# A change to a kernel

A Trainium2 kernel in raw Bass. Each change is traced through the code before it is run; then its result is given, and at the end why.

## The inputs

The reference program's inputs, by name, type and shape:

~~~text
L0_attn_hidden_states: float32 [4, 2048, 256]
L0_attn_Wq: float32 [256, 256]
L0_attn_bq: float32 [256]
L0_attn_Wk: float32 [256, 256]
L0_attn_bk: float32 [256]
L0_attn_Wv: float32 [256, 256]
L0_attn_bv: float32 [256]
L0_attn_Wproj: float32 [16, 256]
L0_attn_log_bandwidth: float32 [16]
L0_ffn_gate_w: float32 [256, 64]
L0_ffn_shared_gate_w: float32 [256, 1]
L0_ffn_shared_gate_up_w: float32 [256, 1024]
L0_ffn_shared_down_w: float32 [512, 256]
L0_ffn_expert_gate_up_w: float32 [64, 256, 256]
L0_ffn_expert_down_w: float32 [64, 128, 256]
~~~

## The kernel

This version passes the check below. Parts that the changes do not touch are left out, as marked.

~~~python
import concourse.bass as bass
from concourse import mybir
from contextlib import ExitStack
fp32 = mybir.dt.float32
u32 = mybir.dt.uint32
i32 = mybir.dt.int32
ALU = mybir.AluOpType
ACT = mybir.ActivationFunctionType
AX = mybir.AxisListType
NB, NT, C, H, D = 4, 2048, 256, 16, 16
KB = NT // 128
NE, CAP, TOPK = 64, 128, 8
NI, NS = 128, 512
TOK = NB * NT
NTILE = TOK // 128
NZB = 5
NCH = 3
NTB = 8
RATE = 1.0
VW = KB * C + 16
class Stream:
    def __init__(self, eng, sem):
        self.eng, self.sem, self.n, self.reached = eng, sem, 0, {}
    def wait(self, *after):
        for t in after:
            if t is not None and t[1] > self.reached.get(id(t[0]), 0):
                self.eng.wait_ge(t[0], t[1])
                self.reached[id(t[0])] = t[1]
    def op(self, fn, *after, inc=True):
        self.wait(*after)
        ins = fn(self.eng)
        if inc:
            ins.then_inc(self.sem, 1)
            self.n += 1
        return (self.sem, self.n)
    def transfer(self, line, fn, *after):
        self.wait(*after)
        fn(self.eng).then_inc(line.sem, 16)
        line.n += 16
        return (line.sem, line.n)
    def dma(self, line, out, in_, *after):
        return self.transfer(line, lambda e: e.dma_start(out, in_), *after)
    def last(self):
        return (self.sem, self.n)
class Line:
    def __init__(self, sem):
        self.sem, self.n = sem, 0
    def done(self):
        return (self.sem, self.n) if self.n else None
def view(a, offset, dims):
    return bass.AP(a.tensor, a.offset + offset, [list(a.ap[0])] + [list(d) for d in dims])
def build(nc, x, WqT, bq, WkT, bk, WvT, bv, WpT, lbw, gates_w, sgu_w, sdn_w, egu_w, edn_w, out):
    with ExitStack() as ctx:
        def sb(name, shape, dt=fp32):
            return ctx.enter_context(nc.sbuf_tensor(name, shape, dt))
        def dram(name, shape):
            return nc.dram_tensor(name, shape, fp32, kind="Internal").ap()
        def line(name):
            return Line(ctx.enter_context(nc.semaphore(name)))
        PE = Stream(nc.tensor, ctx.enter_context(nc.semaphore("s_pe")))
        AC = Stream(nc.scalar, ctx.enter_context(nc.semaphore("s_act")))
        DV = Stream(nc.vector, ctx.enter_context(nc.semaphore("s_dve")))
        PL = Stream(nc.gpsimd, ctx.enter_context(nc.semaphore("s_pool")))
        SP = Stream(nc.sync, ctx.enter_context(nc.semaphore("s_sp")))
        ZQ = dram("zq_rows", (NB, H, H, 128))
        XH = dram("h_rows", (TOK + 128, C + NE))
        X1 = dram("x1_rows", (TOK, C))
        Y = [dram(f"y_rows{i}", (TOK + 128, C)) for i in range(NCH)]
        CUM = dram("cum_rows", (NE, NTILE, 128))
        BASE = dram("base_row", (1, NE * NTILE))
        TB = sb("TB", [128, NTB * NT])
        ZB = sb("ZB", [128, NZB * NT])
        V = [sb(f"V{i}", [128, VW]) for i in range(2)]
        ctxn = sb("ctxn", [128, KB, C])
        scr = sb("scr", [128, 4096])
        BD = sb("BD", [128, 16, 128])
        wq_sb = sb("wq_sb", [128, 2, C])
        wk_sb = sb("wk_sb", [128, 2, C])
        wv_sb = sb("wv_sb", [128, 2, C])
        wg_sb = sb("wg_sb", [128, 2, NE + 1])
        wsgu = sb("wsgu", [128, 2, 2 * NS])
        wsdn = sb("wsdn", [128, 4, C])
# ... lines 83 to 87 left out
        bt = sb("bt", [128, 3, H])
        sB = sb("sB", [128, H])
        nzk = [sb(f"nzk{i}", [128, C]) for i in range(2)]
        mhalf = sb("mhalf", [128, 4])
        st6 = [sb(f"st6{i}", [128, 4, 6]) for i in range(4)]
        mv = [sb(f"mv{i}", [128, 4, 2]) for i in range(4)]
        ve = [sb(f"ve{i}", [128, 4]) for i in range(4)]
        rs = [sb(f"rs{i}", [128, 4]) for i in range(4)]
        zero = sb("zero", [128, 320])
        Lg = sb("Lg", [128, KB, NE + 1])
        sg = sb("sg", [128, KB])
        carry = sb("carry", [NE, 1])
        bs = sb("bs", [NE, NTILE])
        scol = sb("scol", [128, 1])
        scoli = sb("scoli", [128, 1], i32)
        ps = [ctx.enter_context(nc.psum_tensor(f"ps{i}", [128, 512], fp32)) for i in range(8)]
        bank_free = [None] * 8
        xT_v = x.rearrange("b (k i p) c -> b k p i c", p=128, i=4)
        X1v = X1.rearrange("(n i p) c -> n p i c", p=128, i=4)
        XHv = XH[0:TOK, :].rearrange("(n i p) c -> n p i c", p=128, i=4)
        Yv = [y_[0:TOK, :].rearrange("(n i p) c -> n p i c", p=128, i=4) for y_ in Y]
        outv = out.rearrange("b (k i p) c -> (b k) p i c", p=128, i=4)
        l_w = line("l_w")
        l_zero = line("l_zero")
        l_sgu = line("l_sgu")
        for dst, src in ((wq_sb, WqT), (wk_sb, WkT), (wv_sb, WvT)):
            SP.dma(l_w, dst[:, :, :], src.rearrange("(k p) n -> p k n", p=128))
        for dst, src in ((bqc, bq), (bkc, bk)):
            SP.dma(l_w, dst[:, :], src)
        SP.dma(l_w, bvb[:, :], bass.AP(bv.tensor, bv.offset, [[0, 128], [1, C]]))
        SP.dma(l_w, bb[:, :], bass.AP(lbw.tensor, lbw.offset, [[0, 128], [1, H]]))
        bd0 = PL.op(lambda e: e.memset(BD[:, :, :], 0.0))
        w_ready = None
        for h in range(8):
            w_ready = SP.dma(l_w, BD[16 * h:16 * h + 16, :, 16 * h:16 * h + 16], WpT, bd0)
        SP.dma(l_sgu, wg_sb[:, :, :], gates_w.rearrange("(k p) n -> p k n", p=128))
        SP.dma(l_sgu, wsgu[:, :, :], sgu_w.rearrange("(k p) n -> p k n", p=128))
        wf_ready = SP.dma(l_sgu, wsdn[:, :, :], sdn_w.rearrange("(k p) n -> p k n", p=128))
        i0 = PL.op(lambda e: e.memset(ident[:, :], 0.0))
        id_ready = PL.op(lambda e: e.affine_select(out=ident[:, :], in_=ident[:, :], compare_op=ALU.not_equal,
                                                   fill=1.0, base=0, pattern=[[-1, 128]], channel_multiplier=1), i0)
        mh_ready = PL.op(lambda e: e.memset(mhalf[:, :], -0.5))
        io = PL.op(lambda e: e.iota(scoli[:, :], pattern=[[0, 1]], base=0, channel_multiplier=1))
        s_ready = PL.op(lambda e: e.tensor_copy(scol[:, :], scoli[:, :]), io)
        carry_tok = [DV.op(lambda e: e.memset(carry[:, :], 0.0))]
        for i in range(2):
            v_pad = DV.op(lambda e, i=i: e.memset(V[i][:, KB * C:VW], 0.0))
        z_ready = DV.op(lambda e: e.memset(zero[:, :], 0.0))
        SP.dma(l_zero, XH[TOK:TOK + 128, :], zero[:, 0:C + NE], z_ready)
        zero_sent = SP.dma(l_zero, Y[0][TOK:TOK + 128, :], zero[:, 0:C])
        t = AC.op(lambda e: e.activation(bt[:, 0, :], bb[:, :], ACT.Abs), w_ready)
        t = AC.op(lambda e: e.activation(bt[:, 1, :], bt[:, 0, :], ACT.Exp, scale=-1.0), t)
        t = AC.op(lambda e: e.activation(bt[:, 2, :], bt[:, 1, :], ACT.Ln, bias=1.0), t)
        t1 = DV.op(lambda e: e.tensor_scalar(bt[:, 0, :], bb[:, :], 0.0, None, ALU.max), t)
        t2 = DV.op(lambda e: e.tensor_tensor(bt[:, 1, :], bt[:, 0, :], bt[:, 2, :], ALU.add), t1)
        b_ready = DV.op(lambda e: e.tensor_scalar(bb[:, :], bt[:, 1, :], 1e-4, None, ALU.add), t2)
        t3 = DV.op(lambda e: e.tensor_scalar(bt[:, 0, :], bb[:, :], -float(NT), None, ALU.mult), b_ready)
        sB_ready = DV.op(lambda e: e.reciprocal(sB[:, :], bt[:, 0, :]), t3)
        def take(bank, *after):
            return [bank_free[bank], *after]
        free_banks = [0, 1, 2, 3, 4, 5, 6]
        credit = [1e9]
        def unit(fill, evac, delay=3, ready=None, cost=2):
            while not free_banks or credit[0] <= 0 or (ready and not ready()):
                yield
            credit[0] -= cost
            k = free_banks.pop(0)
            p = fill(k)
            for _ in range(delay):
                yield
            bank_free[k] = evac(k, p)
            free_banks.append(k)
        def together(*gens):
            live = list(gens)
            while True:
                for g in list(live):
                    try:
                        next(g)
                    except StopIteration:
                        live.remove(g)
                if not live:
                    return
                yield
        ln_free = [None] * 4
        def rstd(s, ap4, *after):
            for i in range(4):
                a = DV.op(lambda e: e.bn_stats(st6[s][:, i, :], ap4(i)), *after, ln_free[s], inc=(i == 3))
            for i in range(4):
                m = DV.op(lambda e: e.bn_aggr(mv[s][:, i, :], st6[s][:, i, :]), a, inc=(i == 3))
            p = PL.op(lambda e: e.tensor_scalar(ve[s][:, :], view(mv[s][:, 0, 1:2], 0, [[2, 4]]), 1e-5, None,
                                                ALU.add), m)
            return PL.op(lambda e: e.tensor_tensor(rs[s][:, :], ve[s][:, :], mhalf[:, 0:4], ALU.pow), p, mh_ready)
        def normalize(s, dst4, src4, *ready):
            for i in range(4):
                n = DV.op(lambda e: e.tensor_scalar(dst4(i), src4(i), mv[s][:, i, 0:1], rs[s][:, i:i + 1],
                                                    ALU.subtract, ALU.mult), *ready, inc=(i == 3))
            ln_free[s] = n
            return n
        def move(on_dve, dst, src, *after):
            if on_dve:
                return DV.op(lambda e: e.tensor_copy(dst, src), *after)
            return AC.op(lambda e: e.activation(dst, src, ACT.Copy), *after)
        def flip(k, c, src4, *ready):
            for i in range(4):
                p = PE.op(lambda e: e.transpose(ps[k][:, 128 * i:128 * i + 128],
                                                src4(i)[:, 128 * c:128 * c + 128], ident[:, :]),
                          *take(k, *ready, id_ready), inc=(i == 3))
            return p
# ... lines 196 to 200 left out
        def front_gen(b):
# ... lines 202 to 204 left out
            if b:
                xg = [view(S0, 0, [[256, 4], [1, 256]])] * 4
                hT = [view(S0, 1024, [[512, 2], [1, 512]])] * 4
                QK = [view(S0, 2048, [[512, 4], [1, 512]])] * 4
            else:
                xg = [ctxn[:, 4 * i:4 * i + 4, :] for i in range(4)]
                hT = [view(T0, 1024 * i, [[512, 2], [1, 512]]) for i in range(4)]
                QK = [view(T0, 4096 + 2048 * i, [[512, 4], [1, 512]]) for i in range(4)]
# ... lines 213 to 216 left out
            def fetch(blk, *after):
                SP.dma(l_x[blk], xg[blk], xT_v[b, blk], *phase, *after)
                fetched[0] = blk + 1
            def turned(blk, c):
                def fill(k):
                    p = flip(k, c, lambda i: xg[blk][:, i, :], st["n", blk])
                    if b and c == 1 and blk < 3:
                        fetch(blk + 1, p)
                    return p
                def evac(k, p):
                    st["hT"][blk, c] = move(b or c == 0, hT[blk][:, c, :], ps[k][:, :], p, *st["hT_free"], *phase)
                    return st["hT"][blk, c]
                return unit(fill, evac, ready=lambda: not b or not blk or used[blk - 1] == 6, cost=0.5)
            def products(k, blk, todo):
                for out_, lhs, rhs, c, last in todo:
                    p = PE.op(lambda e: e.matmul(out_, lhs, rhs, start=(c == 0), stop=(c == 1)),
                              *take(k, st["hT"][blk, 0], st["hT"][blk, 1], w_ready), inc=last)
                if b:
                    st["hT_free"] = [p]
                used[blk] += 1
                return p
            def values(blk, pair):
                def fill(k):
                    return products(k, blk, [
                        (ps[k][:, 256 * i:256 * i + 256],
                         hT[blk][:, c, 256 * pair + 128 * i:256 * pair + 128 * i + 128], wv_sb[:, c, :], c,
                         i == 1 and c == 1) for i in range(2) for c in range(2)])
                def evac(k, p):
                    o = (4 * blk + 2 * pair) * C
                    st["v"] = DV.op(lambda e: e.tensor_tensor(
                        view(V[par][:, o:o + 1], 0, [[256, 2], [1, 256]]),
                        view(ps[k][:, 0:1], 0, [[256, 2], [1, 256]]),
                        view(bvb[:, 0:1], 0, [[0, 2], [1, 256]]), ALU.add), p, V_free[par], v_pad)
                    return st["v"]
                return unit(fill, evac)
            def project(blk, j):
                (w, bias), m = ((wq_sb, bqc), (wk_sb, bkc))[j // 2], j % 2
                def fill(k):
                    return products(k, blk, [(ps[k][:, :], w[:, c, 128 * m:128 * m + 128], hT[blk][:, c, :], c,
                                              c == 1) for c in range(2)])
                def evac(k, p):
                    dst = QK[blk][:, j, :]
                    after = (p, *st["qk_free"], *phase)
                    if b or j % 2:
                        q = DV.op(lambda e: e.tensor_scalar(dst, ps[k][:, :], bias[:, m:m + 1], None, ALU.add),
                                  *after)
                    else:
                        q = AC.op(lambda e: e.activation(dst, ps[k][:, :], ACT.Identity, bias=bias[:, m:m + 1]),
                                  *after)
                    st["qk"][blk, j] = q
                    return q
                return unit(fill, evac, ready=lambda: not b or mixed[0] == blk)
            def mix(blk):
                def fill(k):
                    for tt in range(16):
                        p = PE.op(lambda e: e.matmul(
                            ps[k][:, 0:128], BD[:, tt, :], view(QK[blk][:, 0, 0:1], tt, [[512, 4], [16, 32]]),
                            start=(tt == 0), stop=(tt == 15)),
                            *take(k, *[st["qk"][blk, j] for j in range(4)], w_ready), inc=(tt == 15))
                    if b:
                        st["qk_free"] = [p]
                    mixed[0] += 1
                    return p
                def evac(k, p):
                    st["z"] = DV.op(lambda e: e.tensor_copy(
                        Zs[:, :, 32 * blk:32 * blk + 32], view(ps[k][:, 0:1], 0, [[32, 4], [1, 32]])), p, *phase)
                    return st["z"]
# ... lines 284 to 310 left out
            for m in range(2):
                dst = bass.AP(ZQ.tensor, ZQ[b].offset + m * 8 * H * 128, [[128, 128], [1, 128]])
                zq = SP.dma(l_zq, dst, Zs[:, m, :], st["z"])
            def fill(k):
                for m in range(2):
                    p = PE.op(lambda e: e.transpose(ps[k][:, 128 * m:128 * m + 128], Zs[:, 2 + m, :],
                                                    ident[:, :]), *take(k, st["z"]), inc=(m == 1))
                return p
            def evac(k, p):
                st["nz"] = DV.op(lambda e: e.tensor_scalar(nzk[par][:, :], ps[k][:, 0:256], -1.0, None, ALU.mult),
                                 p, V_free[par])
                return st["nz"]
# ... lines 323 to 330 left out
        l_sx = [line(f"l_sx{i}") for i in range(4)]
        l_sh = [line(f"l_sh{i}") for i in range(4)]
        l_w2 = [line(f"l_w2{i}") for i in range(4)]
        l_y = line("l_y")
        l_cum = [line(f"l_cum{i}") for i in range(4)]
        ctxn_free = [None]
        def all_of(lines):
            return [l.done() for l in lines]
        class Room:
# ... lines 340 to 390 left out
        def turn_h(blk, c, room, phase, ready):
            def fill(k):
                p = flip(k, c, lambda i: room.h[blk][:, i, :], ready)
                room.h_free[0] = p
                room.flipped += 1
                return p
            def evac(k, p):
                room.hT_tok[blk, c] = move(not room.tail or c == 0, room.hT[blk][:, c, :], ps[k][:, :], p,
                                           *room.hT_free, *phase)
                return room.hT_tok[blk, c]
            return unit(fill, evac, cost=0.5)
        def post_logits(blk, room, phase):
            yield from together(*[turn_h(blk, c, room, phase, room.h_tok[blk]) for c in range(2)])
            def fill(k):
                for i in range(4):
                    for c in range(2):
                        p = PE.op(lambda e: e.matmul(
                            ps[k][:, 65 * i:65 * i + 65], room.hT[blk][:, c, 128 * i:128 * i + 128], wg_sb[:, c, :],
                            start=(c == 0), stop=(c == 1)),
                            *take(k, room.hT_tok[blk, 0], room.hT_tok[blk, 1], wf_ready),
                            inc=(i == 3 and c == 1))
                room.hT_free = [p]
                return p
            def evac(k, p):
                room.lg = DV.op(lambda e: e.tensor_copy(
                    Lg[:, 4 * blk:4 * blk + 4, :], view(ps[k][:, 0:1], 0, [[65, 4], [1, 65]])), p, *phase)
                return room.lg
            yield from unit(fill, evac)
        def post_route(b, blk, room, phase):
            base, o = room.r[blk]
            R4 = view(base, o, [[64, 4], [1, 64]])
            M4 = view(base, o + 256, [[64, 4], [1, 64]])
            E4 = view(base, o + 512, [[65, 4], [1, 65]])
            W4 = R4
            mx = view(base, o + 772, [[8, 4], [1, 8]])
            sm = view(base, o + 804, [[1, 4]])
            sg4 = view(base, o + 808, [[1, 4]])
            b64 = scr[0:NE, 0:1] if not room.tail else TB[0:NE, 0:1]
            cm = view(b64, o + 812, [[1, 512]])
            L4 = Lg[:, 4 * blk:4 * blk + 4, 0:NE]
            prev = (blk - 2) % 4
            free = [*phase] if room.tail else [*phase, room.r_free[prev], l_w2[prev].done(), l_cum[prev].done()]
            for i in range(4):
                a = DV.op(lambda e: e.max(mx[:, i, :], Lg[:, 4 * blk + i, 0:NE]), room.lg, *free, inc=(i == 3))
            yield
            for i in range(4):
                a2 = DV.op(lambda e: e.match_replace(
                    out=R4[:, i, :], in_to_replace=mx[:, i, :], in_values=Lg[:, 4 * blk + i, 0:NE],
                    imm_value=-3.0e38), a, inc=(i == 3))
            yield
            d = DV.op(lambda e: e.tensor_tensor(E4[:, :, 0:64], L4, view(mx, 0, [[8, 4], [0, 64]]), ALU.subtract), a)
            d = DV.op(lambda e: e.tensor_scalar(E4[:, :, 64:65], Lg[:, 4 * blk:4 * blk + 4, 64:65],
                                                -1.0, None, ALU.mult))
            mk = DV.op(lambda e: e.tensor_tensor(M4, R4, L4, ALU.not_equal), a2)
            yield
            ex = AC.op(lambda e: e.activation(E4, E4, ACT.Exp), d)
            def fill(k):
                for i in range(4):
                    pt = PE.op(lambda e: e.transpose(ps[k][0:NE, 128 * i:128 * i + 128], M4[:, i, :], ident[:, :]),
                               *take(k, mk), inc=(i == 3))
                return pt
            def evac(k, pt):
                sc = DV.op(lambda e: e.tensor_tensor_scan(
                    cm, ps[k][0:NE, :], view(zero[0:NE, 0:1], 0, [[0, 512]]), carry[:, :],
                    ALU.add, ALU.add), pt, z_ready, carry_tok[0])
                carry_tok[0] = DV.op(lambda e: e.tensor_copy(carry[:, :], cm[:, 511:512]), sc)
                cb = DV.op(lambda e: e.tensor_copy(bs[:, 16 * b + 4 * blk:16 * b + 4 * blk + 4],
                                                   view(cm, 127, [[128, 4]])))
                SP.dma(l_cum[blk], CUM[:, 16 * b + 4 * blk:16 * b + 4 * blk + 4, :].rearrange("e i t -> e (i t)"),
                       cm, cb)
                return sc
            yield from unit(fill, evac, ready=lambda: room.routed == blk, cost=0.5)
            room.routed = blk + 1
            yield
            a = PL.op(lambda e: e.tensor_tensor(W4, E4[:, :, 0:64], M4, ALU.mult), ex, mk)
            yield
            a = DV.op(lambda e: e.tensor_reduce(sm, W4, AX.X, ALU.add), a)
            a = DV.op(lambda e: e.reciprocal(sm, sm), a)
            g = DV.op(lambda e: e.tensor_scalar(sg4, E4[:, :, 64], 1.0, None, ALU.add))
            room.sg = DV.op(lambda e: e.reciprocal(sg[:, 4 * blk:4 * blk + 4], sg4), g)
            yield
            wn = PL.op(lambda e: e.tensor_tensor(W4, W4, view(sm, 0, [[1, 4], [0, 64]]), ALU.mult), a)
            SP.dma(l_w2[blk], XHv[4 * b + blk][:, :, C:C + NE], W4, wn)
            room.r_free[blk] = room.sg
            yield
        def post_shared(b, room, phase):
            act = room.act
            st = {"act_free": None, "s1": {}, "down": []}
            def fetch_h(blk):
                return SP.dma(l_h, room.h[blk], XHv[4 * b + blk][:, :, 0:C], *all_of(l_sh), l_y.done(),
                              room.h_free[0])
            def gate_up(blk, m, up):
                o = NS * up + 128 * m
                def fill(k):
                    for c in range(2):
                        p = PE.op(lambda e: e.matmul(
                            ps[k][:, :], wsgu[:, c, o:o + 128], room.hT[blk][:, c, :], start=(c == 0), stop=(c == 1)),
                            *take(k, room.hT_tok[blk, 0], room.hT_tok[blk, 1], wf_ready), inc=(c == 1))
                    room.hT_free = [p]
                    return p
                def evac(k, p):
                    if up:
                        st["s2"] = DV.op(lambda e: e.tensor_tensor(act[:, m, :], act[:, m, :], ps[k][:, :], ALU.mult),
                                         p, st["s1"][blk, m])
                        return st["s2"]
                    st["s1"][blk, m] = AC.op(lambda e: e.activation(act[:, m, :], ps[k][:, :], ACT.Silu), p,
                                             st["act_free"], *phase)
                    return st["s1"][blk, m]
                return unit(fill, evac, 4 if up else 3)
            def down(blk, pair):
                def fill(k):
                    for i in range(2):
                        ti = 2 * pair + i
                        for m in range(4):
                            p = PE.op(lambda e: e.matmul(
                                ps[k][:, 256 * i:256 * i + 256], act[:, m, 128 * ti:128 * ti + 128],
                                wsdn[:, m, :], start=(m == 0), stop=(m == 3)), *take(k, st["s2"]),
                                inc=(i == 1 and m == 3))
                    st["act_free"] = p
                    return p
                def evac(k, p):
                    for i in range(2):
                        ti = 2 * pair + i
                        ya = DV.op(lambda e: e.tensor_scalar(
                            room.y[:, ti, :], ps[k][:, 256 * i:256 * i + 256],
                            sg[:, 4 * blk + ti:4 * blk + ti + 1], None, ALU.mult), p, room.sg,
                            l_y.done(), l_h.done(), room.h_free[0], *phase, inc=(i == 1))
                    if pair:
                        SP.dma(l_y, Yv[0][4 * b + blk], room.y, ya)
                    return ya
                return unit(fill, evac, cost=4)
            if not room.tail:
                h_ready = fetch_h(0)
                for _ in range(3):
                    yield
            for blk in range(4):
                turn = [] if room.tail else [turn_h(blk, c, room, phase, h_ready) for c in range(2)]
                yield from together(*turn, *st["down"])
                if not room.tail and blk < 3:
                    h_ready = fetch_h(blk + 1)
                yield from together(*[gate_up(blk, m, up) for m in range(4) for up in range(2)])
                st["down"] = [down(blk, 0), down(blk, 1)]
            yield from together(*st["down"])
# ... lines 534 to 549 left out
        l_zy = line("l_zy")
# ... lines 551 to 554 left out
        def load_zb(n):
            b, g = heads[n]
            s = n % NZB
            src = bass.AP(ZQ.tensor, ZQ[b].offset + g * 128, [[0, 128], [H * 128, H], [1, 128]])
            zb_tok[n] = SP.dma(l_zb[s], ZB[:, s * NT:(s + 1) * NT].rearrange("p (h u) -> p h u", u=128), src,
                               zb_free[s], front[b][0])
        def zero_gen():
            for n in range(NTILE // 4):
                for c in range(1, NCH):
                    SP.dma(l_zy, Yv[c][n], view(zero[:, 0:1], 0, [[0, 4], [1, 256]]), z_ready)
                yield
                yield
        def run(gen, steps):
            for _ in range(steps):
                try:
                    next(gen)
                except StopIteration:
                    return
        def chain(*gens):
            for g in gens:
                yield from g
        ctx_tok = [None]
        tcount = [0]
        def next_tile():
            tb = tcount[0] % NTB
            tcount[0] += 1
            return tb, TB[:, tb * NT:(tb + 1) * NT]
# ... lines 582 to 597 left out
        def attention(b, bg):
# ... lines 599 to 602 left out
            for q in range(4):
# ... lines 604 to 607 left out
                for kb in range(KB):
                    ts = []
                    for j in range(4):
# ... lines 611 to 626 left out
                        m = DV.op(lambda e: e.tensor_scalar(T, T, bb[:, g:g + 1], bb[:, g:g + 1],
                                                            ALU.min, ALU.subtract), a, b_ready)
                        ts.append((T, m, tb))
                    if kb == KB - 1:
                        cb_, cT = next_tile()
                    for nn in range(4):
                        for j in range(4):
                            T, m, tb = ts[j]
                            o = kb * C + (4 * q + j) * D
                            p = PE.op(lambda e: e.matmul(
                                ps[nn][32 * j:32 * j + 32, :], V[par][:, o:o + 32],
                                T[:, 512 * nn:512 * nn + 512], start=(kb == 0), stop=(kb == KB - 1)),
                                m, v_done, bank_free[nn], inc=(j == 3))
                        if kb == KB - 1:
                            c = DV.op(lambda e: e.tensor_copy(
                                cT[:, 512 * nn:512 * nn + 512], ps[nn][:, :]), p, tb_free[cb_])
                            bank_free[nn] = c
                    for _, _, tb in ts:
                        tb_free[tb] = p
                qg = quad_out(q, cb_, cT, c)
            V_free[par] = p
            run(qg, 1000)
            credit[0] = 1e9
            left = sum(1 for _ in bg)
            print("left", b, left)
        run(front_gen(0), 100000)
        free_banks[:] = [4, 5, 6]
        tb_free[:] = [PE.last()] * NTB
        for b in range(NB):
            gens = []
            if b:
                gens.append(post_gen(b - 1, ctx_tok[0]))
            if b + 1 < NB:
                gens.append(front_gen(b + 1))
            if b == 0:
                gens.append(zero_gen())
            attention(b, chain(*gens))
        room = Room(True)
        phase = [*scr_free, PE.last(), AC.last(), DV.last()]
        b = NB - 1
        free_banks[:] = [0, 1, 2, 3, 4, 5, 6]
        run(together(*[post_rows(b, blk, room, phase, ctx_tok[0]) for blk in range(4)]), 1000)
        run(together(*[post_logits(blk, room, phase) for blk in range(4)]), 1000)
        run(together(*[post_route(b, blk, room, phase) for blk in range(4)]), 1000)
        free_banks[:] = [4, 5, 6]
        shared = post_shared(b, room, [*phase, *all_of(l_sx), DV.last()])
        l_bs = line("l_bs")
        l_bb = line("l_bb")
        BB = ZB[:, 0:NE * NTILE]
        MB = ZB[:, NE * NTILE:2 * NE * NTILE]
        Z0 = ctxn[:, 0, 0:1]
        tau, tac, off, tok, e64, over, fi = [view(Z0, NE * i, [[1, NE]]) for i in range(7)]
        idx1 = view(Z0, NE * 7, [[1, NE]]).bitcast(i32)
        idx2 = view(Z0, NE * 8, [[1, NE]]).bitcast(i32)
        e64i = view(Z0, NE * 9, [[1, NE]]).bitcast(i32)
        t = SP.dma(l_bs, BASE.rearrange("a (e i) -> (a e) i", i=NTILE), bs[:, :], DV.last())
        t = SP.dma(l_bb, BB, bass.AP(BASE.tensor, BASE.offset, [[0, 128], [1, NE * NTILE]]), t, AC.last())
        a = PL.op(lambda e: e.iota(e64i, pattern=[[NTILE, NE]], base=0, channel_multiplier=0), ctxn_free[0],
                  DV.last())
        a = PL.op(lambda e: e.tensor_copy(e64, e64i), a)
        m = DV.op(lambda e: e.tensor_scalar(MB, BB, scol[:, 0:1], None, ALU.is_le), t, s_ready, ctxn_free[0])
        m = DV.op(lambda e: e.tensor_reduce(tau, view(MB, 0, [[NTILE, NE], [1, NTILE]]), AX.X, ALU.add), m)
        m2 = DV.op(lambda e: e.tensor_scalar(tac, tau, float(NTILE - 1), None, ALU.min), m)
        m3 = DV.op(lambda e: e.tensor_scalar(over, tau, float(NTILE) - 0.5, scol[:, 0:1], ALU.is_gt, ALU.mult))
        m4 = DV.op(lambda e: e.tensor_tensor(fi, tac, e64, ALU.add), m2, a)
        i1 = DV.op(lambda e: e.tensor_copy(idx1, fi), m4)
        m5 = DV.op(lambda e: e.tensor_scalar(tac, tac, 128.0, None, ALU.mult), m4)
        GN = 8
        G0 = V[0][:, 0:1]
        GR = [view(G0, 0, [[128, GN], [1, 128]]), view(G0, 1024, [[128, GN], [1, 128]])]
        GC = view(G0, 2048, [[128, GN], [1, 128]])
        cum_rows = CUM.rearrange("e i t -> (e i) t")
        l_g = [line("l_g0"), line("l_g1")]
        idx_ready = {}
        g_state = {"gc": [None, None], "r": None, "gt": {}}
        def gather_slots(grp):
            h = grp % 2
            for i in range(GN):
                e_ = grp * GN + i
                g_state["gt"][grp] = PL.transfer(l_g[h], lambda e: e.indirect_dma_start(
                    GR[h][:, i, :], None, cum_rows,
                    bass.IndirectOffsetOnAxis(ap=idx1[:, e_:e_ + 1].bitcast(u32), axis=0)),
                    i1, *all_of(l_cum), g_state["gc"][h])
        def find_slots(grp):
            h = grp % 2
            sl = slice(grp * GN, (grp + 1) * GN)
            gc = DV.op(lambda e: e.tensor_scalar(GC, GR[h], scol[:, 0:1], None, ALU.is_le), g_state["gt"][grp],
                       g_state["r"])
            g_state["gc"][h] = gc
            r = DV.op(lambda e: e.tensor_reduce(off[:, sl], GC, AX.X, ALU.add), gc)
            g_state["r"] = r
            r = DV.op(lambda e: e.tensor_tensor(tok[:, sl], off[:, sl], tac[:, sl], ALU.add), r, m5)
            r = DV.op(lambda e: e.tensor_tensor(fi[:, sl], tok[:, sl], over[:, sl], ALU.add), r, m3)
            idx_ready[grp] = DV.op(lambda e: e.tensor_copy(idx2[:, sl], fi[:, sl]), r)
        NX = 6
        l_ew = [line(f"l_ew{i}") for i in range(NX)]
        l_xe = [line(f"l_xe{i}") for i in range(NX)]
        l_sc = [line(f"l_sc{i}") for i in range(NCH)]
        E0 = V[1][:, 0:1]
        Z1 = ZB[:, 0:1]
        wgu = [view(Z1, 8192 + 320 * i, [[1, 256]]) for i in range(NX)]
        W1 = TB[:, 0:1]
        WX = 8192
        wgu = [view(W1, WX + 768 * i, [[256, 2], [1, 256]]) for i in range(NX)]
        wdn = [view(W1, WX + 768 * i + 512, [[1, 256]]) for i in range(NX)]
        xe = [view(W1, WX + 4608 + 320 * i, [[1, 320]]) for i in range(NX)]
        ye = [view(E0, 256 * i, [[1, 256]]) for i in range(NX)]
        xeT = [view(E0, 1536 + 256 * i, [[128, 2], [1, 128]]) for i in range(2)]
        ae = [view(E0, 2048 + 128 * i, [[1, 128]]) for i in range(2)]
        w_free, x_free, xT_free, a_free, y_free = [None] * NX, [None] * NX, [None] * 2, [None] * 2, [None] * NX
        ew, xt = {}, {}
        begun = [*all_of(l_w2), *all_of(l_cum), PE.last(), DV.last(), PL.last()]
        def load_expert(n):
            s = n % NX
            SP.dma(l_ew[s], wgu[s], egu_w[n].rearrange("(k p) f -> p k f", p=128), w_free[s], *begun)
            ew[n] = SP.dma(l_ew[s], wdn[s], edn_w[n], w_free[s])
        def gather_expert(n):
            s = n % NX
            xt[n] = PL.transfer(l_xe[s], lambda e: e.indirect_dma_start(
                xe[s], None, XH, bass.IndirectOffsetOnAxis(ap=idx2[:, n:n + 1].bitcast(u32), axis=0)),
                idx_ready[n // GN], x_free[s], *begun, *all_of(l_sh), zero_sent)
        for n in range(NX - 1):
            load_expert(n)
        gather_slots(0)
        gather_slots(1)
        run(shared, 12)
        find_slots(0)
        for n in range(NX - 1):
            gather_expert(n)
        run(shared, 12)
        find_slots(1)
        AH = 3
        sc_tok = [None] * NCH
        pend = {}
        def finish(n):
            s, c = n % NX, (n % NCH if n >= 30 else 1 + n % (NCH - 1))
            sc_tok[c] = PL.transfer(l_sc[c], lambda e: e.indirect_dma_start(
                Y[c], bass.IndirectOffsetOnAxis(ap=idx2[:, n:n + 1].bitcast(u32), axis=0), ye[s], None,
                compute_op=ALU.add), pend[n], sc_tok[c], *([l_y.done()] if c == 0 else [l_zy.done()]), zero_sent)
            y_free[s] = sc_tok[c]
        for n in range(NE):
            if n % GN == 0 and n // GN + 2 < NE // GN:
                gather_slots(n // GN + 2)
            if n % GN == GN - 4 and n // GN + 2 < NE // GN:
                find_slots(n // GN + 2)
            if n + NX - 1 < NE:
                load_expert(n + NX - 1)
                gather_expert(n + NX - 1)
            run(shared, 5)
            s, s2 = n % NX, n % 2
            k = 0 + n % 2
            for c in range(2):
                p = PE.op(lambda e: e.transpose(ps[k][:, 128 * c:128 * c + 128], xe[s][:, 128 * c:128 * c + 128],
                                                ident[:, :]), *take(k, xt[n]), inc=(c == 1))
            v = DV.op(lambda e: e.tensor_copy(xeT[s2], view(ps[k][:, 0:1], 0, [[128, 2], [1, 128]])),
                      p, xT_free[s2], *begun)
            bank_free[k] = v
            k = 2
            for f in range(2):
                for c in range(2):
                    p = PE.op(lambda e: e.matmul(
                        ps[k][:, 128 * f:128 * f + 128], wgu[s][:, c, 128 * f:128 * f + 128], xeT[s2][:, c, :],
                        start=(c == 0), stop=(c == 1)), *take(k, v, ew[n]), inc=(f == 1 and c == 1))
            xT_free[s2] = p
            a = AC.op(lambda e: e.activation(ae[s2], ps[k][:, 0:128], ACT.Silu), p, a_free[s2], *begun)
            v = DV.op(lambda e: e.tensor_tensor(ae[s2], ae[s2], ps[k][:, 128:256], ALU.mult), a)
            bank_free[k] = v
            k = 3
            p = PE.op(lambda e: e.matmul(ps[k][:, 0:256], ae[s2], wdn[s], start=True, stop=True), *take(k, v))
            a_free[s2] = w_free[s] = p
            pend[n] = AC.op(lambda e: e.activation(ye[s], ps[k][:, 0:256], ACT.Copy,
                                                   scale=xe[s][:, C + n:C + n + 1]), p, y_free[s])
            bank_free[k] = x_free[s] = pend[n]
            if n:
                finish(n - 1)
        finish(NE - 1)
        run(shared, 100000)
        NF = 3
        l_f = [line(f"l_f{i}") for i in range(NF)]
        l_o = [line(f"l_o{i}") for i in range(NF)]
        F0 = TB[:, 0:1]
        yt = [[view(F0, 5120 * i + 1024 * c, [[256, 4], [1, 256]]) for c in range(NCH + 2)] for i in range(NF)]
        endt = [PE.last(), DV.last(), AC.last(), *all_of(l_sh), *all_of(l_w2)]
        NG = NTILE // 4
        f_tok, f_rs, f_in = {}, {}, {}
        def f_load(n):
            s = n % NF
            for c in range(NCH):
                SP.dma(l_f[s], yt[s][c], Yv[c][n], *sc_tok, l_y.done(), l_zy.done(), l_o[s].done(), *endt)
            f_in[n] = SP.dma(l_f[s], yt[s][NCH], X1v[n], *all_of(l_sx))
        def f_sum(n):
            s = n % NF
            y = yt[s]
            a = PL.op(lambda e: e.tensor_tensor(y[1], y[1], y[2], ALU.add), f_in[n])
            v = DV.op(lambda e: e.tensor_tensor(y[0], y[0], y[1], ALU.add), a)
            f_rs[n] = rstd(s, lambda i: y[0][:, i, :], v)
        def f_out(n):
            s = n % NF
            y = yt[s]
            v = normalize(s, lambda i: y[0][:, i, :], lambda i: y[0][:, i, :], f_rs[n])
            v = DV.op(lambda e: e.tensor_tensor(y[0], y[0], y[NCH], ALU.add), v)
            SP.dma(l_o[s], outv[n], y[0], v)
        for n in range(NF):
            f_load(n)
        f_sum(0)
        for n in range(NG):
            if n + 1 < NG:
                f_sum(n + 1)
            f_out(n)
            if n + NF < NG:
                f_load(n + NF)
        SP.wait(*all_of(l_o), *all_of(l_sc), l_y.done(), l_zy.done(), l_zero.done(), l_bs.done(), *all_of(l_cum),
                *all_of(l_w2), *all_of(l_sh), *all_of(l_sx), l_zq.done())
_A = 'L0_attn_'
_F = 'L0_ffn_'
def kernel(**inputs):
    import numpy as _np
    import concourse.bacc as _bacc
    from concourse import mybir as _mybir
    from concourse.bass_utils import run_bass_kernel_spmd as _run
    g = lambda n: _np.asarray(inputs[n])
    lay = {
        "x": g(_A + 'hidden_states'),
        "WqT": g(_A + 'Wq').T, "bq": g(_A + 'bq').reshape(2, 128).T,
# ... lines 851 to 853 left out
        "lbw": g(_A + 'log_bandwidth'),
        "gates_w": _np.concatenate([g(_F + 'gate_w'), g(_F + 'shared_gate_w')], axis=1),
        "sgu_w": g(_F + 'shared_gate_up_w'), "sdn_w": g(_F + 'shared_down_w'),
        "egu_w": g(_F + 'expert_gate_up_w'), "edn_w": g(_F + 'expert_down_w'),
    }
    nc = _bacc.Bacc("TRN2", target_bir_lowering=False, num_devices=1)
    arrays, args = {}, []
    for n, a in lay.items():
        a = _np.ascontiguousarray(a)
        arrays["in_" + n] = a
        args.append(nc.dram_tensor("in_" + n, a.shape, _mybir.dt.from_np(a.dtype), kind="ExternalInput").ap())
    out = nc.dram_tensor("out_0", (4, 2048, 256), _mybir.dt.float32, kind="ExternalOutput").ap()
# ... lines 866 to 869 left out
~~~

## The check

Each version is built for the chip and then run in the instruction-level simulator with its race detector on. The run must end, and the outputs must be finite and agree with the reference within bounds. A version can fail by a data race, a semaphore race, a deadlock, NaN or inf, wrong values, a read of memory that it has not written, or a refusal by the build. The simulator fills memory that was never written with NaN and refuses most reads of bytes that still belong to an earlier tile.

## Change 1, to the kernel above

~~~diff
--- before.py
+++ after.py
@@ -67,7 +67,6 @@
         X1 = dram("x1_rows", (TOK, C))
         Y = [dram(f"y_rows{i}", (TOK + 128, C)) for i in range(NCH)]
         CUM = dram("cum_rows", (NE, NTILE, 128))
-        BASE = dram("base_row", (1, NE * NTILE))
         TB = sb("TB", [128, NTB * NT])
         ZB = sb("ZB", [128, NZB * NT])
         V = [sb(f"V{i}", [128, VW]) for i in range(2)]
@@ -97,7 +96,6 @@
         Lg = sb("Lg", [128, KB, NE + 1])
         sg = sb("sg", [128, KB])
         carry = sb("carry", [NE, 1])
-        bs = sb("bs", [NE, NTILE])
         scol = sb("scol", [128, 1])
         scoli = sb("scoli", [128, 1], i32)
         ps = [ctx.enter_context(nc.psum_tensor(f"ps{i}", [128, 512], fp32)) for i in range(8)]
@@ -454,10 +452,8 @@
                     cm, ps[k][0:NE, :], view(zero[0:NE, 0:1], 0, [[0, 512]]), carry[:, :],
                     ALU.add, ALU.add), pt, z_ready, carry_tok[0])
                 carry_tok[0] = DV.op(lambda e: e.tensor_copy(carry[:, :], cm[:, 511:512]), sc)
-                cb = DV.op(lambda e: e.tensor_copy(bs[:, 16 * b + 4 * blk:16 * b + 4 * blk + 4],
-                                                   view(cm, 127, [[128, 4]])))
                 SP.dma(l_cum[blk], CUM[:, 16 * b + 4 * blk:16 * b + 4 * blk + 4, :].rearrange("e i t -> e (i t)"),
-                       cm, cb)
+                       cm, sc)
                 return sc
             yield from unit(fill, evac, ready=lambda: room.routed == blk, cost=0.5)
             room.routed = blk + 1
@@ -670,61 +666,88 @@
         run(together(*[post_route(b, blk, room, phase) for blk in range(4)]), 1000)
         free_banks[:] = [4, 5, 6]
         shared = post_shared(b, room, [*phase, *all_of(l_sx), DV.last()])
-        l_bs = line("l_bs")
-        l_bb = line("l_bb")
-        BB = ZB[:, 0:NE * NTILE]
-        MB = ZB[:, NE * NTILE:2 * NE * NTILE]
-        Z0 = ctxn[:, 0, 0:1]
-        tau, tac, off, tok, e64, over, fi = [view(Z0, NE * i, [[1, NE]]) for i in range(7)]
-        idx1 = view(Z0, NE * 7, [[1, NE]]).bitcast(i32)
-        idx2 = view(Z0, NE * 8, [[1, NE]]).bitcast(i32)
-        e64i = view(Z0, NE * 9, [[1, NE]]).bitcast(i32)
-        t = SP.dma(l_bs, BASE.rearrange("a (e i) -> (a e) i", i=NTILE), bs[:, :], DV.last())
-        t = SP.dma(l_bb, BB, bass.AP(BASE.tensor, BASE.offset, [[0, 128], [1, NE * NTILE]]), t, AC.last())
-        a = PL.op(lambda e: e.iota(e64i, pattern=[[NTILE, NE]], base=0, channel_multiplier=0), ctxn_free[0],
+        l_cs = line("l_cs")
+        CS = view(ctxn[:, 0, 0:1], 0, [[128, 32], [1, 128]])
+        hit = view(V[0][:, 0:1], 0, [[128, 32], [1, 128]])
+        E0 = V[1][:, 0:1]
+        idx2 = view(E0, 2304, [[1, NE]]).bitcast(i32)
+        off, tf, ta = [view(E0, 2368 + 64 * i, [[1, NE]]) for i in range(3)]
+        iof = view(E0, 2560, [[1, 128]])
+        ioi = view(E0, 2688, [[1, 128]]).bitcast(i32)
+        shift = view(E0, 2816, [[1, 128]])
+        pick = view(E0, 2944, [[1, 2]])
+        nsc, sc8 = view(E0, 2946, [[1, 1]]), view(E0, 2947, [[1, 1]])
+        prev_c = view(E0, 2976, [[1, 32]])
+        GC = view(E0, 3008, [[128, 4], [1, 128]])
+        t2_ = view(E0, 3520, [[128, 4], [1, 128]])
+        a = PL.op(lambda e: e.iota(ioi, pattern=[[1, 128]], base=0, channel_multiplier=0), PE.last(), AC.last(),
                   DV.last())
-        a = PL.op(lambda e: e.tensor_copy(e64, e64i), a)
-        m = DV.op(lambda e: e.tensor_scalar(MB, BB, scol[:, 0:1], None, ALU.is_le), t, s_ready, ctxn_free[0])
-        m = DV.op(lambda e: e.tensor_reduce(tau, view(MB, 0, [[NTILE, NE], [1, NTILE]]), AX.X, ALU.add), m)
-        m2 = DV.op(lambda e: e.tensor_scalar(tac, tau, float(NTILE - 1), None, ALU.min), m)
-        m3 = DV.op(lambda e: e.tensor_scalar(over, tau, float(NTILE) - 0.5, scol[:, 0:1], ALU.is_gt, ALU.mult))
-        m4 = DV.op(lambda e: e.tensor_tensor(fi, tac, e64, ALU.add), m2, a)
-        i1 = DV.op(lambda e: e.tensor_copy(idx1, fi), m4)
-        m5 = DV.op(lambda e: e.tensor_scalar(tac, tac, 128.0, None, ALU.mult), m4)
-        GN = 8
-        G0 = V[0][:, 0:1]
-        GR = [view(G0, 0, [[128, GN], [1, 128]]), view(G0, 1024, [[128, GN], [1, 128]])]
-        GC = view(G0, 2048, [[128, GN], [1, 128]])
-        cum_rows = CUM.rearrange("e i t -> (e i) t")
-        l_g = [line("l_g0"), line("l_g1")]
+        io_ready = PL.op(lambda e: e.tensor_copy(iof, ioi), a)
+        a = PL.op(lambda e: e.memset(shift, 0.0))
+        a = PL.op(lambda e: e.affine_select(out=shift, in_=shift, compare_op=ALU.not_equal, fill=1.0, base=1,
+                                            pattern=[[-1, 128]], channel_multiplier=1), a)
+        sh_ready = PL.op(lambda e: e.memset(shift[:, 64:65], 0.0), a)
+        for h in range(2):
+            a = DV.op(lambda e: e.tensor_scalar(pick[64 * h:64 * h + 64, 0:1], scol[64 * h:64 * h + 64, :], 128.0,
+                                                -8064.0 - 8192.0 * h, ALU.mult, ALU.add), a)
+        DV.op(lambda e: e.memset(pick[:, 1:2], 1.0))
+        DV.op(lambda e: e.tensor_scalar(nsc, scol[:, 0:1], -1.0, None, ALU.mult))
+        k_ready = DV.op(lambda e: e.tensor_scalar(sc8, scol[:, 0:1], 8064.0, None, ALU.add))
+        for h in range(2):
+            t = SP.dma(l_cs, CS[64 * h:64 * h + 64], CUM[32 * h:32 * h + 32].rearrange("e i t -> i e t"),
+                       *all_of(l_cum), DV.last(), ctxn_free[0])
+        p = PE.op(lambda e: e.matmul(ps[7][:, 0:32], shift, CS[:, :, 127], start=True, stop=True),
+                  *take(7, sh_ready, t))
+        prev_ready = DV.op(lambda e: e.tensor_copy(prev_c, ps[7][:, 0:32]), p)
+        bank_free[7] = prev_ready
+        order = [32 * (g % 2) + 8 * (g // 2) + i for g in range(8) for i in range(8)]
         idx_ready = {}
-        g_state = {"gc": [None, None], "r": None, "gt": {}}
-        def gather_slots(grp):
-            h = grp % 2
-            for i in range(GN):
-                e_ = grp * GN + i
-                g_state["gt"][grp] = PL.transfer(l_g[h], lambda e: e.indirect_dma_start(
-                    GR[h][:, i, :], None, cum_rows,
-                    bass.IndirectOffsetOnAxis(ap=idx1[:, e_:e_ + 1].bitcast(u32), axis=0)),
-                    i1, *all_of(l_cum), g_state["gc"][h])
-        def find_slots(grp):
-            h = grp % 2
-            sl = slice(grp * GN, (grp + 1) * GN)
-            gc = DV.op(lambda e: e.tensor_scalar(GC, GR[h], scol[:, 0:1], None, ALU.is_le), g_state["gt"][grp],
-                       g_state["r"])
-            g_state["gc"][h] = gc
-            r = DV.op(lambda e: e.tensor_reduce(off[:, sl], GC, AX.X, ALU.add), gc)
-            g_state["r"] = r
-            r = DV.op(lambda e: e.tensor_tensor(tok[:, sl], off[:, sl], tac[:, sl], ALU.add), r, m5)
-            r = DV.op(lambda e: e.tensor_tensor(fi[:, sl], tok[:, sl], over[:, sl], ALU.add), r, m3)
-            idx_ready[grp] = DV.op(lambda e: e.tensor_copy(idx2[:, sl], fi[:, sl]), r)
+        g_state = {"hit": {}, "r": None}
+        def find_hits(c):
+            H_ = hit[:, 8 * c:8 * c + 8, :]
+            for i in range(2):
+                sl = slice(8 * c + 4 * i, 8 * c + 4 * i + 4)
+                s4 = view(iof, 0, [[0, 4], [1, 128]])
+                last = view(CS[:, sl, 127:128], 0, [[128, 4], [0, 128]])
+                a = DV.op(lambda e: e.tensor_tensor(hit[:, sl, :], s4, view(prev_c, 8 * c + 4 * i,
+                                                                           [[1, 4], [0, 128]]), ALU.is_ge),
+                          prev_ready, io_ready)
+                m = DV.op(lambda e: e.tensor_tensor(t2_, s4, last, ALU.is_lt), t, g_state["r"])
+                g_state["r"] = g_state["hit"][c, i] = DV.op(
+                    lambda e: e.tensor_tensor(hit[:, sl, :], hit[:, sl, :], t2_, ALU.mult), a, m)
+        def find_slots(g):
+            h, c = g % 2, g // 2
+            for i in range(2):
+                while not free_banks:
+                    next(shared)
+                k = free_banks.pop(0)
+                rows_ = slice(64 * h, 64 * h + 64)
+                e0 = 32 * h + 8 * c + 4 * i
+                for j in range(4):
+                    e_ = 8 * c + 4 * i + j
+                    p = PE.op(lambda e: e.matmul(ps[k][:, 128 * j:128 * j + 128], hit[rows_, e_, :], CS[rows_, e_, :],
+                                                 start=True, stop=True), *take(k, g_state["hit"][c, i], t), inc=False)
+                    p = PE.op(lambda e: e.matmul(ps[7][:, 2 * (e0 + j):2 * (e0 + j) + 2], hit[rows_, e_, :],
+                                                 pick[rows_, :], start=True, stop=True), *take(7, k_ready),
+                              inc=(j == 3))
+                sl = slice(e0, e0 + 4)
+                u = DV.op(lambda e: e.tensor_scalar(tf[:, sl], view(ps[7][:, 0:1], 2 * e0 + 1, [[2, 4]]),
+                                                    nsc, sc8, ALU.mult, ALU.add), p, k_ready)
+                u = DV.op(lambda e: e.tensor_tensor(ta[:, sl], view(ps[7][:, 0:1], 2 * e0, [[2, 4]]), tf[:, sl],
+                                                    ALU.add), u)
+                bank_free[7] = u
+                gc = DV.op(lambda e: e.tensor_scalar(GC, view(ps[k][:, 0:1], 0, [[128, 4], [1, 128]]), scol[:, 0:1],
+                                                     None, ALU.is_le), p, g_state.get("gc"))
+                bank_free[k] = gc
+                free_banks.append(k)
+                r = DV.op(lambda e: e.tensor_reduce(off[:, sl], GC, AX.X, ALU.add), gc)
+                g_state["gc"] = r
+                r = DV.op(lambda e: e.tensor_tensor(tf[:, sl], off[:, sl], ta[:, sl], ALU.add), r, u)
+                idx_ready[g] = DV.op(lambda e: e.tensor_copy(idx2[:, sl], tf[:, sl]), r)
         NX = 6
         l_ew = [line(f"l_ew{i}") for i in range(NX)]
         l_xe = [line(f"l_xe{i}") for i in range(NX)]
         l_sc = [line(f"l_sc{i}") for i in range(NCH)]
-        E0 = V[1][:, 0:1]
-        Z1 = ZB[:, 0:1]
-        wgu = [view(Z1, 8192 + 320 * i, [[1, 256]]) for i in range(NX)]
         W1 = TB[:, 0:1]
         WX = 8192
         wgu = [view(W1, WX + 768 * i, [[256, 2], [1, 256]]) for i in range(NX)]
@@ -736,24 +759,26 @@
         w_free, x_free, xT_free, a_free, y_free = [None] * NX, [None] * NX, [None] * 2, [None] * 2, [None] * NX
         ew, xt = {}, {}
         begun = [*all_of(l_w2), *all_of(l_cum), PE.last(), DV.last(), PL.last()]
+        GN = 8
         def load_expert(n):
             s = n % NX
-            SP.dma(l_ew[s], wgu[s], egu_w[n].rearrange("(k p) f -> p k f", p=128), w_free[s], *begun)
-            ew[n] = SP.dma(l_ew[s], wdn[s], edn_w[n], w_free[s])
+            SP.dma(l_ew[s], wgu[s], egu_w[order[n]].rearrange("(k p) f -> p k f", p=128), w_free[s], *begun)
+            ew[n] = SP.dma(l_ew[s], wdn[s], edn_w[order[n]], w_free[s])
         def gather_expert(n):
             s = n % NX
             xt[n] = PL.transfer(l_xe[s], lambda e: e.indirect_dma_start(
-                xe[s], None, XH, bass.IndirectOffsetOnAxis(ap=idx2[:, n:n + 1].bitcast(u32), axis=0)),
+                xe[s], None, XH, bass.IndirectOffsetOnAxis(ap=idx2[:, order[n]:order[n] + 1].bitcast(u32), axis=0)),
                 idx_ready[n // GN], x_free[s], *begun, *all_of(l_sh), zero_sent)
+        l_x1 = line("l_px")
+        x1s = [view(ZB[:, 0:1], 1024 * i, [[256, 4], [1, 256]]) for i in range(10)]
+        for i in range(len(x1s)):
+            SP.dma(l_x1, x1s[i], X1v[i], *all_of(l_sx), *begun, AC.last())
         for n in range(NX - 1):
             load_expert(n)
-        gather_slots(0)
-        gather_slots(1)
-        run(shared, 12)
+        find_hits(0)
         find_slots(0)
         for n in range(NX - 1):
             gather_expert(n)
-        run(shared, 12)
         find_slots(1)
         AH = 3
         sc_tok = [None] * NCH
@@ -761,13 +786,13 @@
         def finish(n):
             s, c = n % NX, (n % NCH if n >= 30 else 1 + n % (NCH - 1))
             sc_tok[c] = PL.transfer(l_sc[c], lambda e: e.indirect_dma_start(
-                Y[c], bass.IndirectOffsetOnAxis(ap=idx2[:, n:n + 1].bitcast(u32), axis=0), ye[s], None,
+                Y[c], bass.IndirectOffsetOnAxis(ap=idx2[:, order[n]:order[n] + 1].bitcast(u32), axis=0), ye[s], None,
                 compute_op=ALU.add), pend[n], sc_tok[c], *([l_y.done()] if c == 0 else [l_zy.done()]), zero_sent)
             y_free[s] = sc_tok[c]
         for n in range(NE):
-            if n % GN == 0 and n // GN + 2 < NE // GN:
-                gather_slots(n // GN + 2)
-            if n % GN == GN - 4 and n // GN + 2 < NE // GN:
+            if n % (2 * GN) == 2 and n // (2 * GN) + 1 < 4:
+                find_hits(n // (2 * GN) + 1)
+            if n % GN == 4 and n // GN + 2 < NE // GN:
                 find_slots(n // GN + 2)
             if n + NX - 1 < NE:
                 load_expert(n + NX - 1)
@@ -795,7 +820,7 @@
             p = PE.op(lambda e: e.matmul(ps[k][:, 0:256], ae[s2], wdn[s], start=True, stop=True), *take(k, v))
             a_free[s2] = w_free[s] = p
             pend[n] = AC.op(lambda e: e.activation(ye[s], ps[k][:, 0:256], ACT.Copy,
-                                                   scale=xe[s][:, C + n:C + n + 1]), p, y_free[s])
+                                                   scale=xe[s][:, C + order[n]:C + order[n] + 1]), p, y_free[s])
             bank_free[k] = x_free[s] = pend[n]
             if n:
                 finish(n - 1)
@@ -813,7 +838,9 @@
             s = n % NF
             for c in range(NCH):
                 SP.dma(l_f[s], yt[s][c], Yv[c][n], *sc_tok, l_y.done(), l_zy.done(), l_o[s].done(), *endt)
-            f_in[n] = SP.dma(l_f[s], yt[s][NCH], X1v[n], *all_of(l_sx))
+            f_in[n] = l_f[s].done()
+            if n >= len(x1s):
+                f_in[n] = SP.dma(l_f[s], yt[s][NCH], X1v[n], *all_of(l_sx))
         def f_sum(n):
             s = n % NF
             y = yt[s]
@@ -824,7 +851,8 @@
             s = n % NF
             y = yt[s]
             v = normalize(s, lambda i: y[0][:, i, :], lambda i: y[0][:, i, :], f_rs[n])
-            v = DV.op(lambda e: e.tensor_tensor(y[0], y[0], y[NCH], ALU.add), v)
+            v = DV.op(lambda e: e.tensor_tensor(y[0], y[0], x1s[n] if n < len(x1s) else y[NCH], ALU.add), v,
+                      l_x1.done())
             SP.dma(l_o[s], outv[n], y[0], v)
         for n in range(NF):
             f_load(n)
@@ -835,7 +863,7 @@
             f_out(n)
             if n + NF < NG:
                 f_load(n + NF)
-        SP.wait(*all_of(l_o), *all_of(l_sc), l_y.done(), l_zy.done(), l_zero.done(), l_bs.done(), *all_of(l_cum),
+        SP.wait(*all_of(l_o), *all_of(l_sc), l_y.done(), l_zy.done(), l_zero.done(), l_cs.done(), *all_of(l_cum),
                 *all_of(l_w2), *all_of(l_sh), *all_of(l_sx), l_zq.done())
 _A = 'L0_attn_'
 _F = 'L0_ffn_'
~~~

### Trace

1. The hunks in order.
   - `BASE`, `bs` and the `cb` copy are removed. The `CUM` store now waits on `sc`.
   - The tail setup loses `BB`, `MB`, `GR`, `l_bs`, `l_bb` and `l_g`. It gains `CS` (all 4096 floats of `ctxn`), `hit` (`V[0]` 0..4095), and small tiles at `V[1]` 2304..4031.
   - It also gains `l_cs`, a matmul into `ps[7]`, the list `order`, and the new `find_hits` and `find_slots`.
   - Expert indices become `order[n]`.
   - Ten `X1` blocks are prefetched to `ZB` on `l_px`, and the final sum reads them.
   - The two early `run(shared, 12)` calls go, and the last wait names `l_cs`.

2. The `CUM` store. Does it lose an order by waiting on `sc`? `sc` is the scan that writes `cm`. The carry copy and the DMA only read `cm`. A later writer of the same slot waits on `r_free` (a later DVE token than the carry copy) and `l_cum[prev]`. The removed `cb` copy wrote only `bs`. Closed.

3. Loading `CS`. Two DMAs put `CUM[32h:32h+32]` as `i e t` onto partitions 64h..64h+63, 32·128 floats each. Both add 16 to `l_cs`, so the kept `t` is 32, the full sum. They wait on `all_of(l_cum)`, `DV.last()` and `ctxn_free[0]`. All 128 partitions of `CS` are written, and 32·128 = 4096 equals KB·C.

4. The shift matmul. `affine_select` keeps values except where 1 + p − j = 0, so `shift[p, p+1] = 1`. The product at row m is row m−1 of `CS[:, :, 127]`. Column 64 is zeroed, so row 64 gets 0, as row 0 does. `sh_ready` follows the select, `take(7, ...)` carries the earlier `bank_free[7]`, and `prev_c` is copied after `p`. Both operands are fp32 over partitions 0..127, and the output is 32 columns.

5. Constants. `pick` column 0 on half h is 128p − 8064 − 8192h, which is 128(i − 63) for tile i. Its DVE writer waits on the Pool select, which comes after the iota waiting on `PE.last()`, `AC.last()` and `DV.last()`, so old readers of `V[1]` are done. `scol` was written earlier by Pool, so that Pool token covers it. `nsc` = −s and `sc8` = s + 8064, and `k_ready` is the last DVE token of the set. The 64-partition slices start at 0 and 64 on both operands.

6. Arithmetic of a slot s.
   - Hit in tile i: `hit` is 1 only where prev ≤ s < last. Count is 1, `tf` = 8064, `ta` = 128i, and the matmul returns that tile's running counts. `off` counts those ≤ s, giving 128i + off, the token row.
   - No hit: count 0 gives `tf` = s + 8064. The gathered row is all 0, so `off` = 128, and the index is 8192 + s = TOK + s, a padding row. The removed code gave 8064 + 128 + s, the same.
   - The integers are small enough for fp32.

7. `find_hits` trips. For c = 0, i = 0 the DVE writes `hit[:, 0:4]` after `prev_ready` and `io_ready`. `prev_ready` stands behind a PE matmul later than attention, so the `V[0]` readers have finished. `t2_` waits on `g_state["r"]`, the previous multiply, and the multiply waits on both inputs. The name `t` is a late-bound outer variable; nothing printed after the `l_cs` DMAs rebinds it. For c = 3 the last column group is 28..31.

8. `find_slots` banks. Do PE writes meet DVE reads in `ps[7]`? Each batch waits on `take(7, k_ready)`, where `bank_free[7]` is the second read `u`; the first read is an earlier DVE instruction that `u` waits for. For g = 0, i = 0, columns 0..7 overwrite the old prev columns, already copied. Each matmul is a single group with `start=True`; the Trainium skill's PSUM page says this clears bits and not data, so the other columns of the bank stand. Only j = 3 increments; PE matmuls complete in program order as the skill's TensorE page states, so `p` covers all eight.

9. Row tiles. The lower half uses rows 0..63 and the upper rows 64..127, and the skill's PSUM page warns of two row tiles writing one bank at once. Between g = 0 and g = 1 the PE waits on `u`, which follows g = 0's `p`; for `ps[k]` it waits on `gc`. The tiles cannot overlap.

10. Order of calls. `find_slots(0)` and `(1)` need c = 0. `find_hits(1)` is at n = 2, slots 2 and 3 at n = 4 and 12; hits 2 at 18, slots 4 and 5 at 20 and 28; hits 3 at 34, slots 6 and 7 at 36 and 44. `gather_expert(16)` is issued at n = 11, after slots 2. `order[8g + i]` is 32(g%2) + 8(g//2) + i, equal to e0's range, so `idx_ready[n // GN]` matches. `GC` waits on the last reduction.

11. `shared` now starts in the loop. Could `finish(30)` add into `Y[0]` before the last shared store is emitted? With three banks, eight `gate_up` units with delays 3 and 4 fill at rounds 1,1,1,4,4,5,7,8 and end at round 12, so 11 yields. Each pair of downs takes 3. The total is 4·11 + 4·3 = 56 steps. The loop runs 5 per trip, so emission ends near n = 11; `finish(30)` runs in trip 31, and `l_y.done()` then covers all four stores. In `find_slots`, `next(shared)` frees a bank when all are held; no cyclic wait appears.

12. The prefetch. Ten blocks of 1024 fill `ZB` 0..10239, exactly NZB·NT. Each waits on `l_sx` for its source, and on `begun` and `AC.last()` for old readers. `l_x1.done()` is read after all ten, so 160 is the full count. For n < 10, `f_in` is the token of three loads, 48 on first use; slot reuse waits on `l_o`. For n ≥ 10 the fourth load is kept. `y[NCH]` unloaded is never read for n < 10.

13. Where `Room(True)` puts `h`, `hT`, `act` and `y` is left out. If one lies in the newly taken parts of `ZB`, `V` or `ctxn` while live, it would clash, and the prefetch does not name `l_sh`. The printed lines do not show such an overlap, so no fault is asserted.

14. Remaining operands. Every `tensor_tensor` has at most one PSUM input, Pool touches only SBUF, scalars are `[128, 1]` fp32, and the removed names are not used again. `l_cs` and `l_px` are single lines, each waited on at one value, its full count.

15. Weighing. No printed line gives a fault. The riskiest new access is the shared `ps[7]` written by PE beside DVE reads, closed by `bank_free[7] = u` with `take(7, k_ready)`. The unseen tail layout beside the `ZB` prefetch is the remaining risk. The forecast is a pass; a data race would be the likeliest failure.

Verdict before the run: it passes the check (chance of passing: 75 in 100).

### Result

The version passed the check.

## Why change 1 passed

A near version failed with a data race:

~~~text
PsumBankConflict: PSUM bank conflict (core 0): DVE READ(ps7) and the earlier PE WRITE(ps7) both use PSUM bank 7, partitions 0-31, and nothing orders them: the earlier instruction is PE instruction #5817 and engine DVE is only synchronized with PE instructions through #5809.
Prior Instruction I-13577 :  PE Matmult out=[dt.float32@ps7_set+14:[[512, 128], [1, 2]]] in=[dt.float32@V1_set+2944:[[4112, 64], [1, 2]], dt.float32@V0_set+896:[[4112, 64], [1, 128]]] start_tensor_calc=True stop_tensor_calc=True tile_size=(64, 128) tile_position=(0, 0)  update:S[s_pe]++1
[cut]
~~~

From that version to this one:

~~~diff
--- before.py
+++ after.py
@@ -731,18 +731,18 @@
                                                  pick[rows_, :], start=True, stop=True), *take(7, k_ready),
                               inc=(j == 3))
+                sl = slice(e0, e0 + 4)
+                u = DV.op(lambda e: e.tensor_scalar(tf[:, sl], view(ps[7][:, 0:1], 2 * e0 + 1, [[2, 4]]),
+                                                    nsc, sc8, ALU.mult, ALU.add), p, k_ready)
+                u = DV.op(lambda e: e.tensor_tensor(ta[:, sl], view(ps[7][:, 0:1], 2 * e0, [[2, 4]]), tf[:, sl],
+                                                    ALU.add), u)
+                bank_free[7] = u
                 gc = DV.op(lambda e: e.tensor_scalar(GC, view(ps[k][:, 0:1], 0, [[128, 4], [1, 128]]), scol[:, 0:1],
                                                      None, ALU.is_le), p, g_state.get("gc"))
                 bank_free[k] = gc
                 free_banks.append(k)
-                sl = slice(e0, e0 + 4)
                 r = DV.op(lambda e: e.tensor_reduce(off[:, sl], GC, AX.X, ALU.add), gc)
                 g_state["gc"] = r
-                u = DV.op(lambda e: e.tensor_scalar(tf[:, sl], view(ps[7][:, 0:1], 2 * e0 + 1, [[2, 4]]),
-                                                    nsc, sc8, ALU.mult, ALU.add), k_ready)
-                u = DV.op(lambda e: e.tensor_tensor(ta[:, sl], view(ps[7][:, 0:1], 2 * e0, [[2, 4]]), tf[:, sl],
-                                                    ALU.add), u)
                 r = DV.op(lambda e: e.tensor_tensor(tf[:, sl], off[:, sl], ta[:, sl], ALU.add), r, u)
                 idx_ready[g] = DV.op(lambda e: e.tensor_copy(idx2[:, sl], tf[:, sl]), r)
-            bank_free[7] = r
         NX = 6
         l_ew = [line(f"l_ew{i}") for i in range(NX)]
~~~

The easiest place to break is bank 7. `find_slots` writes counts there from the PE while the DVE reads earlier counts from the same bank. The passing version sets `bank_free[7] = u` inside the `i` loop, straight after the two reads, so `*take(7, k_ready)` makes the next batch's writes wait for them.

The near version set `bank_free[7] = r` only after both trips. In g = 0 the trip `i = 1` therefore met the old token from `prev_ready`, and nothing held its bank 7 writes behind the `i = 0` reads.

The message fits. The write at `ps7_set+14` reads `V0_set+896` = 7·128, which is e0 = 4, j = 3: the last count of g = 0, i = 1. A batch has eight matmuls, so #5809 is eight before #5817, the end of i = 0. The DVE read is likely one of the i = 0 reads of `ps[7]`. Dropping `p` from the first read was not the gap, because the preceding `gc` already waited on `p`.

The deciding rule comes from the message and the Trainium skill's PSUM page: PE and DVE must not touch one bank and quadrant unordered, even at disjoint columns.

On a chip. No chip run of this version is shown, and a pass in the simulator leaves that open.

The trace in hindsight. The forecast was right; step 8 decided it by naming `take(7, k_ready)` and `u`. Three statements are too wide.

Step 2, "A later writer of the same slot waits on `r_free`" and `l_cum[prev]`: the printed list `free` names those two only outside the tail. With `room.tail` it is `[*phase]` alone, and whether tail blocks share a slot is in left-out lines.

Step 8, "Each batch waits on take(7, k_ready), where bank_free[7] is the second read `u`": the first of the sixteen batches meets `prev_ready`, the other fifteen meet `u`.

Step 9, "for `ps[k]` it waits on `gc`. The tiles cannot overlap": with no shared step yet run, g = 0 takes banks 4 and 5 and g = 1 starts on bank 6, whose token is older than these `gc`. Its first matmul, in another bank, is not held by the `u` of g = 0, i = 1; only writes to the same bank are kept apart.

Step 13 rested on left-out lines; the pass settles its layout doubt for the simulator only.

To carry over. When a loop reuses one PSUM bank for PE results that the DVE reads on every trip, check that the token guarding the bank is renewed after each trip's last read, not once after the loop, even where the trips use disjoint columns.
